# GRU over item sequences with a softmax classifier

A Trainium2 kernel in raw Bass, and a series of changes to it. Each change is traced through the code, then its result is given.

The kernel first projects every row of `emb` through `W`, stores the results in the DRAM tensor `table`, and adds a pad row that pins the update gate; the input has 512 rows of 200 steps and the classifier has 100 classes. The recurrence then runs 200 steps for two chains of 256 batch columns: the gpsimd engine gathers table rows into `ring`, and the tensor engine transposes them into PSUM and adds the products of `U_sb` and `h`. The scalar engine applies the sigmoids and the tanh, and the vector engine forms the reset term, the candidate input and the new `h`. Closing matmuls on `Wout_sb` write `bank[0]`, from which the vector and scalar engines compute a softmax. All order between engines and DMAs comes from explicit semaphores, and most of those in the recurrence are one per chain and counted by step.

## The inputs

The reference program's inputs, by name, type and shape:

~~~text
r_item_seq: int32 [512, 200]
L0_rec_emb: float32 [12500, 128]
L0_rec_W: float32 [128, 384]
L0_rec_U: float32 [128, 384]
L0_rec_b_i: float32 [384]
L0_rec_b_r: float32 [384]
L0_rec_Wout: float32 [128, 100]
L0_rec_bout: float32 [100]
~~~

## The kernel

This version passes the check below.

~~~python
from contextlib import ExitStack
import concourse.bass as bass
from concourse import mybir
F32 = mybir.dt.float32
I32 = mybir.dt.int32
ALU = mybir.AluOpType
ACT = mybir.ActivationFunctionType
AX = mybir.AxisListType
P = 128
BLOCKS = 4
CHAINS = 2
PER = BLOCKS // CHAINS
RING = 8
HALF = RING // 2
GROUP = 4
AHEAD = 4
PINNED = 1.0e30
def gru(nc: bass.Bass, item_seq, emb, W, U, b_i, b_r, Wout, bout, out):
    BATCH, STEPS = item_seq.shape
    ITEMS, D = emb.shape
    GATES = W.shape[1]
    CLASSES = Wout.shape[1]
    COLS = PER * P
    assert D == P and GATES == 3 * D and BATCH == BLOCKS * P and STEPS % RING == 0
    TURNS = STEPS // RING
    TILES = ITEMS // P
    REST = ITEMS - TILES * P
    GROUPS = TILES // GROUP
    assert TILES == GROUPS * GROUP + 1 and 0 < REST < P and GROUPS % AHEAD == 0
    table = nc.dram_tensor("table", [ITEMS + 1, GATES], F32, kind="Internal").ap()
    table_tiles = table[0:TILES * P, :].rearrange("(p j) n -> p j n", j=TILES)
    emb_tiles = emb[0:TILES * P, :].rearrange("(p j) d -> p j d", j=TILES)
    with ExitStack() as ctx:
        def sb(name, shape, dt=F32):
            return ctx.enter_context(nc.sbuf_tensor(name, shape, dt))
        def sem(name):
            return ctx.enter_context(nc.semaphore(name))
        def per_chain(name):
            return [sem(f"{name}{c}") for c in range(CHAINS)]
        emb_in = [sb(f"emb_in{q}", [P, GROUP * D]) for q in range(AHEAD)]
        emb_t = [sb(f"emb_t{p}", [P, GROUP * D]) for p in range(2)]
        proj = [sb(f"proj{p}", [P, GROUP, GATES]) for p in range(2)]
        ring = sb("ring", [P, RING, BLOCKS, GATES])
        seq = sb("seq", [P, BLOCKS, STEPS], I32)
        row_f = sb("row_f", [P, BLOCKS, STEPS])
        pad_f = sb("pad_f", [P, BLOCKS, STEPS])
        row_table = sb("row_table", [P, STEPS, BLOCKS], I32)
        row_now = sb("row_now", [P, 2, HALF * BLOCKS], I32)
        pad_row = sb("pad_row", [1, GATES])
        ident = sb("ident", [P, P])
        W_sb = sb("W_sb", [P, GATES])
        U_sb = sb("U_sb", [P, GATES])
        Wout_sb = sb("Wout_sb", [P, CLASSES])
        bout_sb = sb("bout_sb", [P, CLASSES])
        bi = sb("bi", [P, 3])
        br = sb("br", [P, 3])
        b_gates = sb("b_gates", [P, 2])
        b_keep = sb("b_keep", [P, 1])
        h = [sb(f"h{c}", [P, COLS]) for c in range(CHAINS)]
        r = [sb(f"r{c}", [P, COLS]) for c in range(CHAINS)]
        z = [sb(f"z{c}", [P, COLS]) for c in range(CHAINS)]
        one_z = [sb(f"one_z{c}", [P, COLS]) for c in range(CHAINS)]
        rh = [sb(f"rh{c}", [P, COLS]) for c in range(CHAINS)]
        pre = [sb(f"pre{c}", [P, COLS]) for c in range(CHAINS)]
        cand = [sb(f"cand{c}", [P, COLS]) for c in range(CHAINS)]
        zh = [sb(f"zh{c}", [P, COLS]) for c in range(CHAINS)]
        zc = [sb(f"zc{c}", [P, COLS]) for c in range(CHAINS)]
        logits = sb("logits", [P, BLOCKS, CLASSES])
        probs = sb("probs", [P, BLOCKS, CLASSES])
        top = sb("top", [P, BLOCKS])
        neg_top = sb("neg_top", [P, BLOCKS])
        total = sb("total", [P, BLOCKS])
        inv_total = sb("inv_total", [P, BLOCKS])
        bank = [ctx.enter_context(nc.psum_tensor(f"bank{i}", [P, 512], F32)) for i in range(8)]
        reset_bank = [bank[1], bank[5]]
        update_bank = [bank[2], bank[6]]
        cand_bank = [bank[3], bank[7]]
        emb_bank = bank[0:2]
        proj_bank = bank[2:6]
        s_seq = sem("seq_loaded")
        s_w = sem("W_loaded")
        s_params = sem("parameters_loaded")
        s_const = sem("constants_ready")
        s_ident0 = sem("ident_zeroed")
        s_ident = sem("ident_ready")
        s_idx = sem("index_steps")
        s_table_rows = sem("table_rows_ready")
        s_bias = sem("biases_ready")
        s_emb = [sem(f"emb_loaded{q}") for q in range(AHEAD)]
        s_embt = sem("emb_transposed")
        s_embc = sem("emb_t_copied")
        s_proj = sem("projected")
        s_pact = sem("proj_copied_scalar")
        s_pdve = sem("proj_copied_vector")
        s_store = [sem(f"table_stored{q}") for q in range(2)]
        s_padrow = sem("pad_row_stored")
        s_now = [sem(f"rows_staged{q}") for q in range(2)]
        s_slot = [per_chain(f"slot{s}_gathered") for s in range(RING)]
        s_free = per_chain("slots_free")
        s_paced = sem("gathers_paced")
        s_reset = per_chain("reset_summed")
        s_update = per_chain("update_summed")
        s_cand = per_chain("cand_summed")
        s_r = per_chain("r_ready")
        s_z = per_chain("z_ready")
        s_zz = per_chain("one_z_ready")
        s_rh = per_chain("rh_ready")
        s_pre = per_chain("pre_ready")
        s_tanh = per_chain("cand_ready")
        s_zc = per_chain("zc_ready")
        s_h = per_chain("h_ready")
        s_logit_ps = sem("logits_summed")
        s_logit = sem("logits_ready")
        s_top = sem("top_ready")
        s_ntop = sem("neg_top_ready")
        s_exp = sem("exp_ready")
        s_inv = sem("inv_ready")
        s_prob = sem("probs_ready")
        s_out = sem("out_stored")
        block = ctx.enter_context(nc.Block())
        def over_turns(eng, one_turn):
            one_turn(0)
            with eng.Fori(1, TURNS) as turn:
                one_turn(turn)
        def positive(x):
            return not isinstance(x, int) or x > 0
        def over_groups(eng, batch):
            batch(0)
            with eng.Fori(1, GROUPS // AHEAD - 1) as n:
                batch(n * AHEAD)
            batch(GROUPS - AHEAD)
        @block.sync
        def _(sp):
            def load_emb(g, q):
                sp.dma_start(emb_in[q][:, :].rearrange("p (j d) -> p j d", d=D),
                             emb_tiles[:, bass.ds(g * GROUP, GROUP), :]).then_inc(s_emb[q], 16)
            load_emb(0, 0)
            sp.dma_start(W_sb[:, :], W).then_inc(s_w, 16)
            for q in range(1, AHEAD):
                load_emb(q, q)
            sp.dma_start(seq[:, :, :], item_seq.rearrange("(k p) t -> p k t", p=P)).then_inc(s_seq, 16)
            for dst, src in ((U_sb, U), (bi, b_i), (br, b_r), (Wout_sb, Wout), (bout_sb, bout.partition_broadcast(P))):
                sp.dma_start(dst[:, :], src).then_inc(s_params, 16)
            sp.wait_ge(s_const, 1)
            sp.dma_start(table[ITEMS:ITEMS + 1, :], pad_row[:, :]).then_inc(s_padrow, 16)
            def store(g, p):
                sp.wait_ge(s_pact, (g + 1) * (GROUP // 2))
                sp.wait_ge(s_pdve, (g + 1) * (GROUP // 2))
                sp.dma_start(table_tiles[:, bass.ds(g * GROUP, GROUP), :], proj[p][:, :, :]).then_inc(s_store[p], 16)
            def batch(g):
                for q in range(AHEAD):
                    sp.wait_ge(s_embt, g + q + 1)
                    if not isinstance(g, int) or g + q + AHEAD < GROUPS:
                        load_emb(g + q + AHEAD, q)
                    elif g + q + AHEAD == GROUPS:
                        sp.dma_start(emb_in[0][:, 0:D], emb_tiles[:, TILES - 1, :]).then_inc(s_emb[0], 16)
                        sp.dma_start(emb_in[0][0:REST, D:2 * D], emb[TILES * P:ITEMS, :]).then_inc(s_emb[0], 16)
                    store(g + q, q % 2)
            over_groups(sp, batch)
            sp.wait_ge(s_pact, GROUPS * (GROUP // 2) + 1)
            sp.dma_start(table_tiles[:, TILES - 1, :], proj[0][:, 0, :]).then_inc(s_store[0], 16)
            sp.wait_ge(s_pdve, GROUPS * (GROUP // 2) + 1)
            sp.dma_start(table[TILES * P:ITEMS, :], proj[0][0:REST, 1, :]).then_inc(s_store[0], 16)
            def stage_rows(turn, q):
                sp.dma_start(row_now[:, q, :],
                             row_table[:, :, :].rearrange("p t k -> p (t k)")[
                                 :, bass.ds((turn * RING + q * HALF) * BLOCKS, HALF * BLOCKS)]
                             ).then_inc(s_now[q], 16)
            sp.wait_ge(s_table_rows, 1)
            stage_rows(0, 0)
            stage_rows(0, 1)
            with sp.Fori(1, TURNS) as turn:
                for q in range(2):
                    for s in range(q * HALF, (q + 1) * HALF):
                        for c in range(CHAINS):
                            sp.wait_ge(s_slot[s][c], turn * (16 * PER))
                    stage_rows(turn, q)
            sp.wait_ge(s_prob, BLOCKS)
            sp.dma_start(out.rearrange("(k p) n -> p k n", p=P), probs[:, :, :]).then_inc(s_out, 16)
            sp.wait_ge(s_out, 16)
        @block.gpsimd
        def _(pool):
            pool.memset(ident[:, :], 0.0).then_inc(s_ident0, 1)
            pool.wait_ge(s_ident0, 1)
            pool.affine_select(out=ident[:, :], in_=ident[:, :], compare_op=ALU.not_equal, fill=1.0,
                               base=0, pattern=[[-1, P]], channel_multiplier=1).then_inc(s_ident, 1)
            def gather(s, k, dst, src, rows):
                pool.indirect_dma_start(dst, None, src, bass.IndirectOffsetOnAxis(rows, 0)
                                        ).then_inc(s_slot[s][k // PER], 16)
            pool.wait_ge(s_store[0], 16 * (GROUPS // 2 + 2))
            pool.wait_ge(s_store[1], 16 * (GROUPS // 2))
            pool.wait_ge(s_padrow, 16)
            def one_turn(turn):
                for s in range(RING):
                    if s % HALF == 0:
                        pool.wait_ge(s_now[s // HALF], turn * 16 + 16)
                    for c in range(CHAINS):
                        if positive(turn):
                            pool.wait_ge(s_free[c], (turn - 1) * RING + s + 1)
                        pool.sem_inc(s_paced, 1)
                        for k in range(c * PER, (c + 1) * PER):
                            i = (s % HALF) * BLOCKS + k
                            gather(s, k, ring[:, s, k, :], table, row_now[:, s // HALF, i:i + 1])
            over_turns(pool, one_turn)
        @block.tensor
        def _(pe):
            def transpose_group(g, q, tiles=GROUP):
                if tiles == GROUP:
                    pe.wait_ge(s_emb[q], (g - q) * (16 // AHEAD) + 16)
                else:
                    pe.wait_ge(s_emb[q], 16 * (GROUPS // AHEAD + 2))
                if not isinstance(g, int) or g >= 2:
                    pe.wait_ge(s_embc, g - 1)
                for j in range(tiles):
                    n = P if tiles == GROUP or j == 0 else REST
                    last = pe.matmul(emb_bank[q % 2][:, j * P:j * P + n], emb_in[q][0:n, j * D:(j + 1) * D],
                                     ident[0:n, 0:n], start=(j == 0), stop=True, is_transpose=True,
                                     skip_group_check=True)
                last.then_inc(s_embt, 1)
            def project_group(g, p, tiles=GROUP):
                pe.wait_ge(s_embc, g + 1)
                for j in range(tiles):
                    n = P if tiles == GROUP or j == 0 else REST
                    if not isinstance(g, int) or g >= 1:
                        pe.wait_ge((s_pact, s_pdve)[j % 2], (g - 1) * (GROUP // 2) + j // 2 + 1)
                    pe.matmul(proj_bank[j][0:n, 0:GATES], emb_t[p][:, j * P:j * P + n], W_sb[:, :],
                              start=True, stop=True).then_inc(s_proj, 1)
            pe.wait_ge(s_ident, 1)
            transpose_group(0, 0)
            pe.wait_ge(s_w, 16)
            def batch(g):
                for q in range(AHEAD):
                    if isinstance(g, int) and g + q + 1 == GROUPS:
                        transpose_group(GROUPS, 0, 2)
                    else:
                        transpose_group(g + q + 1, (q + 1) % AHEAD)
                    project_group(g + q, q % 2)
            over_groups(pe, batch)
            project_group(GROUPS, 0, 2)
            def transpose_rows(turn, s, c):
                t = turn * RING + s
                pe.wait_ge(s_slot[s][c], (turn + 1) * (16 * PER))
                if positive(t):
                    pe.wait_ge(s_zz[c], t)
                    pe.wait_ge(s_pre[c], t)
                for dst, col, g in ((reset_bank[c], 0, 1), (cand_bank[c], COLS, 2), (update_bank[c], 0, 0)):
                    for b in range(PER):
                        last = pe.matmul(dst[:, col + b * P:col + (b + 1) * P],
                                         ring[:, s, c * PER + b, g * D:(g + 1) * D], ident[:, :],
                                         start=(b == 0), stop=False, is_transpose=True,
                                         skip_group_check=True)
                last.then_inc(s_free[c], 1)
            def recur(t, c):
                pe.wait_ge(s_h[c], t + 1)
                pe.matmul(reset_bank[c][:, 0:COLS], U_sb[:, D:2 * D], h[c][:, :], start=False,
                          stop=True, skip_group_check=True).then_inc(s_reset[c], 1)
                pe.matmul(cand_bank[c][:, 0:COLS], U_sb[:, 2 * D:3 * D], h[c][:, :], start=False,
                          stop=True, skip_group_check=True).then_inc(s_cand[c], 1)
                pe.matmul(update_bank[c][:, 0:COLS], U_sb[:, 0:D], h[c][:, :], start=False,
                          stop=True, skip_group_check=True).then_inc(s_update[c], 1)
            pe.wait_ge(s_pact, GROUPS * (GROUP // 2) + 1)
            pe.wait_ge(s_pdve, GROUPS * (GROUP // 2) + 1)
            pe.wait_ge(s_params, 16 * 5)
            def one_turn(turn):
                for s in range(RING):
                    for c in range(CHAINS):
                        transpose_rows(turn, s, c)
                        recur(turn * RING + s, c)
            over_turns(pe, one_turn)
            for k in range(BLOCKS):
                c, b = k // PER, k % PER
                if b == 0:
                    pe.wait_ge(s_h[c], STEPS + 1)
                last = pe.matmul(bank[0][:, k * CLASSES:(k + 1) * CLASSES], h[c][:, b * P:(b + 1) * P],
                                 Wout_sb[:, :], start=(k == 0), stop=True, skip_group_check=True)
            last.then_inc(s_logit_ps, 1)
        @block.scalar
        def _(act):
            def copy_proj(g, p, j):
                act.wait_ge(s_proj, g * GROUP + j + 1)
                if not isinstance(g, int) or g >= 2:
                    act.wait_ge(s_store[p], (g - p) * 8)
                act.copy(proj[p][:, j, :], proj_bank[j][:, 0:GATES]).then_inc(s_pact, 1)
            def batch(g):
                for q in range(AHEAD):
                    for j in range(0, GROUP, 2):
                        copy_proj(g + q, q % 2, j)
            over_groups(act, batch)
            copy_proj(GROUPS, 0, 0)
            def gates(t, c):
                act.wait_ge(s_reset[c], t + 1)
                act.activation(r[c][:, :], reset_bank[c][:, 0:COLS], ACT.Sigmoid,
                               bias=b_gates[:, 1:2]).then_inc(s_r[c], 1)
                act.wait_ge(s_update[c], t + 1)
                act.activation(z[c][:, :], update_bank[c][:, 0:COLS], ACT.Sigmoid,
                               bias=b_gates[:, 0:1]).then_inc(s_z[c], 1)
                act.activation(one_z[c][:, :], update_bank[c][:, 0:COLS], ACT.Sigmoid,
                               bias=b_keep[:, 0:1], scale=-1.0).then_inc(s_zz[c], 1)
            def candidate(t, c):
                act.wait_ge(s_pre[c], t + 1)
                act.activation(cand[c][:, :], pre[c][:, :], ACT.Tanh, bias=bi[:, 2:3]).then_inc(s_tanh[c], 1)
            act.wait_ge(s_bias, 1)
            def one_turn(turn):
                for s in range(RING):
                    for c in range(CHAINS):
                        gates(turn * RING + s, c)
                        candidate(turn * RING + s, c)
            over_turns(act, one_turn)
            act.wait_ge(s_ntop, 1)
            for k in range(BLOCKS):
                act.activation(probs[:, k, :], logits[:, k, :], ACT.Exp, bias=neg_top[:, k:k + 1],
                               accum_out=total[:, k:k + 1]).then_inc(s_exp, 1)
        @block.vector
        def _(dve):
            dve.memset(pad_row[:, :], 0.0).then_inc(s_idx, 1)
            for c in range(CHAINS):
                dve.memset(h[c][:, :], 0.0).then_inc(s_h[c], 1)
            dve.wait_ge(s_idx, 1)
            dve.memset(pad_row[:, 0:D], PINNED).then_inc(s_const, 1)
            dve.wait_ge(s_seq, 16)
            dve.tensor_scalar(row_f[:, :, :], seq[:, :, :], 0.0, float(ITEMS), ALU.is_lt, ALU.mult).then_inc(s_idx, 1)
            dve.wait_ge(s_idx, 2)
            dve.tensor_tensor(row_f[:, :, :], row_f[:, :, :], seq[:, :, :], ALU.add).then_inc(s_idx, 1)
            dve.wait_ge(s_idx, 3)
            dve.tensor_scalar(row_f[:, :, :], row_f[:, :, :], 0.0, float(ITEMS - 1), ALU.max, ALU.min).then_inc(s_idx, 1)
            dve.wait_ge(s_idx, 4)
            dve.tensor_scalar(pad_f[:, :, :], seq[:, :, :], 0.0, float(ITEMS), ALU.is_equal, ALU.mult).then_inc(s_idx, 1)
            dve.wait_ge(s_idx, 5)
            dve.tensor_tensor(row_table[:, :, :], row_f[:, :, :].rearrange("p k t -> p t k"),
                              pad_f[:, :, :].rearrange("p k t -> p t k"), ALU.add).then_inc(s_table_rows, 1)
            dve.wait_ge(s_params, 16 * 5)
            dve.tensor_tensor(b_gates[:, :], bi[:, 0:2], br[:, 0:2], ALU.add).then_inc(s_idx, 1)
            dve.wait_ge(s_idx, 6)
            dve.tensor_scalar(b_keep[:, :], b_gates[:, 0:1], -1.0, None, ALU.mult).then_inc(s_bias, 1)
            def copy_emb(g, p, cols=GROUP * P):
                dve.wait_ge(s_embt, g + 1)
                if not isinstance(g, int) or g >= 2:
                    dve.wait_ge(s_proj, (g - 1) * GROUP)
                dve.tensor_copy(emb_t[p][:, 0:cols], emb_bank[p][:, 0:cols]).then_inc(s_embc, 1)
            def copy_proj(g, p, j, n=P):
                dve.wait_ge(s_proj, g * GROUP + j + 1)
                if not isinstance(g, int) or g >= 2:
                    dve.wait_ge(s_store[p], (g - p) * 8)
                dve.tensor_copy(proj[p][0:n, j, :], proj_bank[j][0:n, 0:GATES]).then_inc(s_pdve, 1)
            copy_emb(0, 0)
            def batch(g):
                for q in range(AHEAD):
                    if isinstance(g, int) and g + q + 1 == GROUPS:
                        copy_emb(GROUPS, 0, P + REST)
                    else:
                        copy_emb(g + q + 1, (q + 1) % 2)
                    for j in range(1, GROUP, 2):
                        copy_proj(g + q, q % 2, j)
            over_groups(dve, batch)
            copy_proj(GROUPS, 0, 1, REST)
            def reset_h(t, c):
                dve.wait_ge(s_cand[c], t + 1)
                dve.wait_ge(s_r[c], t + 1)
                dve.scalar_tensor_tensor(out=rh[c][:, :], in0=cand_bank[c][:, 0:COLS],
                                         scalar=br[:, 2:3], in1=r[c][:, :], op0=ALU.add,
                                         op1=ALU.mult).then_inc(s_rh[c], 1)
            def add_x(t, c):
                dve.wait_ge(s_rh[c], t + 1)
                dve.tensor_tensor(pre[c][:, :], rh[c][:, :], cand_bank[c][:, COLS:2 * COLS],
                                  ALU.add).then_inc(s_pre[c], 1)
            def kept(t, c):
                dve.wait_ge(s_z[c], t + 1)
                dve.tensor_tensor(zh[c][:, :], z[c][:, :], h[c][:, :], ALU.mult)
            def added(t, c):
                dve.wait_ge(s_tanh[c], t + 1)
                dve.tensor_tensor(zc[c][:, :], one_z[c][:, :], cand[c][:, :], ALU.mult).then_inc(s_zc[c], 1)
            def new_h(t, c):
                dve.wait_ge(s_zc[c], t + 1)
                dve.tensor_tensor(h[c][:, :], zh[c][:, :], zc[c][:, :], ALU.add).then_inc(s_h[c], 1)
            def half_step(t, c, t_other):
                if t_other is not None:
                    added(t_other, 1 - c)
                reset_h(t, c)
                if t_other is not None:
                    new_h(t_other, 1 - c)
                add_x(t, c)
                kept(t, c)
            def one_turn(turn):
                for s in range(RING):
                    t = turn * RING + s
                    half_step(t, 0, t - 1 if positive(t) else None)
                    half_step(t, 1, t)
            over_turns(dve, one_turn)
            added(STEPS - 1, 1)
            new_h(STEPS - 1, 1)
            dve.wait_ge(s_logit_ps, 1)
            for k in range(BLOCKS):
                dve.tensor_tensor(logits[:, k, :], bank[0][:, k * CLASSES:(k + 1) * CLASSES],
                                  bout_sb[:, :], ALU.add).then_inc(s_logit, 1)
            dve.wait_ge(s_logit, BLOCKS)
            dve.tensor_reduce(top[:, :], logits[:, :, :], AX.X, ALU.max).then_inc(s_top, 1)
            dve.wait_ge(s_top, 1)
            dve.tensor_scalar(neg_top[:, :], top[:, :], -1.0, None, ALU.mult).then_inc(s_ntop, 1)
            dve.wait_ge(s_exp, BLOCKS)
            dve.reciprocal(inv_total[:, :], total[:, :]).then_inc(s_inv, 1)
            dve.wait_ge(s_inv, 1)
            for k in range(BLOCKS):
                dve.tensor_scalar(probs[:, k, :], probs[:, k, :], inv_total[:, k:k + 1], None,
                                  ALU.mult).then_inc(s_prob, 1)
_INS = ["r_item_seq", "L0_rec_emb", "L0_rec_W", "L0_rec_U", "L0_rec_b_i", "L0_rec_b_r", "L0_rec_Wout", "L0_rec_bout"]
def kernel(**inputs):
    import numpy as np
    import concourse.bacc as bacc
    from concourse.bass_utils import run_bass_kernel_spmd as run
    nc = bacc.Bacc("TRN2", target_bir_lowering=False, num_devices=1)
    arrays, args = {}, []
    for name in _INS:
        a = np.asarray(inputs[name])
        if name in ("L0_rec_b_i", "L0_rec_b_r"):
            a = a.reshape(3, -1).T
        a = np.ascontiguousarray(a)
        arrays[f"in_{name}"] = a
        args.append(nc.dram_tensor(f"in_{name}", a.shape, mybir.dt.from_np(a.dtype), kind="ExternalInput").ap())
    shape = (inputs["r_item_seq"].shape[0], inputs["L0_rec_Wout"].shape[1])
    out = nc.dram_tensor("out_probs", shape, F32, kind="ExternalOutput").ap()
    gru(nc, *args, out)
    return run(nc, [arrays], core_ids=[0]).results[0]["out_probs"]
~~~

## The check

Each version is built for the chip and then run in the instruction-level simulator with its race detector on. The run must end, and the outputs must be finite and agree with the reference within bounds. A version can fail by a data race (a PSUM bank conflict among them), a semaphore race, a deadlock, NaN or inf, wrong values, a read of memory that it has not written, or a refusal by the build. The simulator fills memory that was never written with NaN and refuses most reads of bytes that still belong to an earlier tile.

## Change 1, to the kernel above

~~~diff
--- before.py
+++ after.py
@@ -390,7 +390,7 @@
             new_h(STEPS - 1, 1)
             dve.wait_ge(s_logit_ps, 1)
             for k in range(BLOCKS):
-                dve.tensor_tensor(logits[:, k, :], bank[0][:, k * CLASSES:(k + 1) * CLASSES],
+                dve.tensor_tensor(logits[:, k, :], bank[7][:, k * CLASSES:(k + 1) * CLASSES],
                                   bout_sb[:, :], ALU.add).then_inc(s_logit, 1)
             dve.wait_ge(s_logit, BLOCKS)
             dve.tensor_reduce(top[:, :], logits[:, :, :], AX.X, ALU.max).then_inc(s_top, 1)
~~~

The vector engine's final additions of `bout_sb` take their first input from `bank[7]` instead of `bank[0]`, with the matmuls on `Wout_sb` left as they were. Two things are to be checked: whether the columns of `bank[7]` read into `logits` hold the products of `h` and `Wout_sb`, and whether the wait on `s_logit_ps` covers the last write to those columns.

The closing loop on the tensor engine writes `bank[0][:, k * CLASSES:(k + 1) * CLASSES]`, which is columns 0 to 399 of `bank[0]`. `bank[7]` is `cand_bank[1]`. For step 199 of chain 1 the transposes put candidate rows of `ring` into its columns 256 to 511, and `recur` puts the product of `U_sb[:, 2 * D:3 * D]` and `h[1]` into columns 0 to 255. No matmul on `Wout_sb` writes this bank. Its columns hold features on the partitions and batch rows along the free axis, so they are not logits.

`dve.wait_ge(s_logit_ps, 1)` waits for the last of the four matmuls on `Wout_sb`, which concern `bank[0]`. The last write to `bank[7]` is the candidate matmul of step 199, and the vector engine already waited for `s_cand[1]` at 200 in `reset_h`. The read is therefore ordered and finds finite numbers.

The softmax then runs over candidate terms: block 0 takes columns 0 to 99, and block 3 takes columns 300 to 399. `probs` comes out normalised but wrong.

Verdict: it gives wrong values.

Result: the version gave wrong values.

~~~text
output 0 (512, 100): relative error 1.062e-01 (under 2e-2 is asked for); farthest at (387, 13): 0.012880926951766014 for 0.008541836403310299
~~~

## Change 2, to the kernel above

~~~diff
--- before.py
+++ after.py
@@ -72,7 +72,7 @@
         total = sb("total", [P, BLOCKS])
         inv_total = sb("inv_total", [P, BLOCKS])
         bank = [ctx.enter_context(nc.psum_tensor(f"bank{i}", [P, 512], F32)) for i in range(8)]
-        reset_bank = [bank[1], bank[5]]
+        reset_bank = [[bank[0], bank[1]], [bank[4], bank[5]]]
         update_bank = [bank[2], bank[6]]
         cand_bank = [bank[3], bank[7]]
         emb_bank = bank[0:2]
@@ -98,7 +98,7 @@
         s_slot = [per_chain(f"slot{s}_gathered") for s in range(RING)]
         s_free = per_chain("slots_free")
         s_paced = sem("gathers_paced")
-        s_reset = per_chain("reset_summed")
+        s_reset = [[sem(f"reset_summed{c}{b}") for b in range(PER)] for c in range(CHAINS)]
         s_update = per_chain("update_summed")
         s_cand = per_chain("cand_summed")
         s_r = per_chain("r_ready")
@@ -243,17 +243,20 @@
                 if positive(t):
                     pe.wait_ge(s_zz[c], t)
                     pe.wait_ge(s_pre[c], t)
-                for dst, col, g in ((reset_bank[c], 0, 1), (cand_bank[c], COLS, 2), (update_bank[c], 0, 0)):
-                    for b in range(PER):
-                        last = pe.matmul(dst[:, col + b * P:col + (b + 1) * P],
-                                         ring[:, s, c * PER + b, g * D:(g + 1) * D], ident[:, :],
-                                         start=(b == 0), stop=False, is_transpose=True,
+                reset, update, cands = reset_bank[c], update_bank[c], cand_bank[c]
+                for b in range(PER):
+                    for dst, g, start in ((reset[b][:, 0:P], 1, True),
+                                          (cands[:, COLS + b * P:COLS + (b + 1) * P], 2, b == 0),
+                                          (update[:, b * P:(b + 1) * P], 0, b == 0)):
+                        last = pe.matmul(dst, ring[:, s, c * PER + b, g * D:(g + 1) * D], ident[:, :],
+                                         start=start, stop=False, is_transpose=True,
                                          skip_group_check=True)
                 last.then_inc(s_free[c], 1)
             def recur(t, c):
                 pe.wait_ge(s_h[c], t + 1)
-                pe.matmul(reset_bank[c][:, 0:COLS], U_sb[:, D:2 * D], h[c][:, :], start=False,
-                          stop=True, skip_group_check=True).then_inc(s_reset[c], 1)
+                for b in range(PER):
+                    pe.matmul(reset_bank[c][b][:, 0:P], U_sb[:, D:2 * D], h[c][:, b * P:(b + 1) * P],
+                              start=False, stop=True, skip_group_check=True).then_inc(s_reset[c][b], 1)
                 pe.matmul(cand_bank[c][:, 0:COLS], U_sb[:, 2 * D:3 * D], h[c][:, :], start=False,
                           stop=True, skip_group_check=True).then_inc(s_cand[c], 1)
                 pe.matmul(update_bank[c][:, 0:COLS], U_sb[:, 0:D], h[c][:, :], start=False,
@@ -288,9 +291,11 @@
             over_groups(act, batch)
             copy_proj(GROUPS, 0, 0)
             def gates(t, c):
-                act.wait_ge(s_reset[c], t + 1)
-                act.activation(r[c][:, :], reset_bank[c][:, 0:COLS], ACT.Sigmoid,
-                               bias=b_gates[:, 1:2]).then_inc(s_r[c], 1)
+                for b in range(PER):
+                    act.wait_ge(s_reset[c][b], t + 1)
+                    last = act.activation(r[c][:, b * P:(b + 1) * P], reset_bank[c][b][:, 0:P],
+                                          ACT.Sigmoid, bias=b_gates[:, 1:2])
+                last.then_inc(s_r[c], 1)
                 act.wait_ge(s_update[c], t + 1)
                 act.activation(z[c][:, :], update_bank[c][:, 0:COLS], ACT.Sigmoid,
                                bias=b_gates[:, 0:1]).then_inc(s_z[c], 1)
~~~

Each chain's reset sum is split by block into two banks and two semaphores, and `gates` runs one sigmoid per block. Two things are to be checked: whether all earlier readers of `bank[0]` and `bank[4]` have finished before `transpose_rows` writes them, and whether one increment of `s_r[c]`, on the last sigmoid, covers both halves of `r[c]` for `reset_h`.

`bank[0]` is `emb_bank[0]` in the table phase, read by `copy_emb`, which raises `s_embc` to GROUPS + 1; `project_group(GROUPS, 0, 2)` waits for that count. `bank[4]` is `proj_bank[2]`, read by the scalar engine's `copy_proj`, and `pe.wait_ge(s_pact, GROUPS * (GROUP // 2) + 1)` waits for all of those copies. Both waits precede `over_turns(pe, one_turn)`. In later steps the wait on `s_zz[c]` names `one_z`, which follows both sigmoids on the scalar engine. The closing matmuls into `bank[0]` wait for `s_h[0]` at 201, behind the last `reset_h` and its wait on `s_r[0]`.

Each `s_reset[c][b]` rises once per step, matching `t + 1`. The sigmoids fill columns 0 to 127 and 128 to 255 of `r[c]`. The Trainium skill's page on PSUM calls ScalarE's queue strict FIFO and says that an attached increment fires on completion, so the second sigmoid's increment stands behind both halves.

Each `reset[b]` transpose has `start` True in its own bank, and the block's matmul adds to those columns.

Verdict: it passes the check.

Result: the version passed the check.

## Change 3, to the kernel above

~~~diff
--- before.py
+++ after.py
@@ -271,7 +271,7 @@
                 c, b = k // PER, k % PER
                 if b == 0:
                     pe.wait_ge(s_h[c], STEPS + 1)
-                last = pe.matmul(bank[0][:, k * CLASSES:(k + 1) * CLASSES], h[c][:, b * P:(b + 1) * P],
+                last = pe.matmul(bank[7][:, k * CLASSES:(k + 1) * CLASSES], h[c][:, b * P:(b + 1) * P],
                                  Wout_sb[:, :], start=(k == 0), stop=True, skip_group_check=True)
             last.then_inc(s_logit_ps, 1)
         @block.scalar
~~~

The closing matmuls on `Wout_sb` write their products into `bank[7]` instead of `bank[0]`, and the vector engine's additions into `logits` are unchanged. Two things are to be checked: whether the last reads of `cand_bank[1]` by `reset_h` and `add_x` are finished before the first of these matmuls, and whether the bank read into `logits` is the bank that they write.

At step 199 the vector engine runs `half_step(t, 1, t)`, whose order is `added` for chain 0, `reset_h` for chain 1, `new_h` for chain 0, `add_x` for chain 1, then `kept`. `new_h` for chain 0 raises `s_h[0]` to 201. The tensor engine's matmul for `k` = 0 waits only for that count, `pe.wait_ge(s_h[c], STEPS + 1)` with `c` = 0. `reset_h` stands before that increment, but `add_x` stands after it and reads `cand_bank[1][:, COLS:2 * COLS]`, which is `bank[7]`. The wait on `s_h[1]` comes only at `k` = 2, and the last wait on `s_pre[1]` asked for 199, not 200.

So the first matmul may write columns 0 to 99 of `bank[7]` while `add_x` reads columns 256 to 511. The Trainium skill's page on PSUM counts two engines in one bank and quadrant as a collision even at disjoint columns, so a chip is harmed too.

The additions into `logits` still read `bank[0]`, which holds old embedding transposes. That second fault comes later, behind `s_logit_ps`.

Verdict: it fails with a data race.

Result: the version failed with a data race.

~~~text
PsumBankConflict: PSUM bank conflict (core 0): PE WRITE(bank7) and the earlier DVE READ(bank7) both use PSUM bank 7, partitions 0-31, and nothing orders them: the earlier instruction is DVE instruction #2082 and engine PE is only synchronized with DVE instructions through #2081. Two engines may not access one 2048-byte PSUM bank within the same 32-partition quadrant at the same time, reads included and whether or not their bytes overlap (here partitions 0-127 on DVE and 0-127 on PE): the bank is one single-ported RAM per partition and the hardware does not arbitrate. On trn2 the NEFF runs to completion and NRT reports TRAINIUM_NC_ERROR_TYPE_PSUM_COLLISION (NRT_EXEC_COMPLETED_WITH_ERR, code 1004), a colliding read can return corrupted data and a colliding Activation or DVE write is mostly dropped; measured for every pairing of a PE write, an Activation read or write and a DVE read or write in one block, clean across quadrants and across banks. Order the two with a semaphore wait, or put them on different banks. (neuron-cc's scheduler fences such pairs, in a pass concourse does not run; Tile serializes the accesses to each PSUM bank.)
[cut]
~~~

## Change 4, to the kernel above

~~~diff
--- before.py
+++ after.py
@@ -2,6 +2,7 @@
 import concourse.bass as bass
 from concourse import mybir
 F32 = mybir.dt.float32
+BF16 = mybir.dt.bfloat16
 I32 = mybir.dt.int32
 ALU = mybir.AluOpType
 ACT = mybir.ActivationFunctionType
@@ -10,7 +11,7 @@
 BLOCKS = 4
 CHAINS = 2
 PER = BLOCKS // CHAINS
-RING = 8
+RING = 20
 HALF = RING // 2
 GROUP = 4
 AHEAD = 4
@@ -37,10 +38,11 @@
             return ctx.enter_context(nc.semaphore(name))
         def per_chain(name):
             return [sem(f"{name}{c}") for c in range(CHAINS)]
-        emb_in = [sb(f"emb_in{q}", [P, GROUP * D]) for q in range(AHEAD)]
-        emb_t = [sb(f"emb_t{p}", [P, GROUP * D]) for p in range(2)]
-        proj = [sb(f"proj{p}", [P, GROUP, GATES]) for p in range(2)]
+        raw = sb("raw", [P, RING, BLOCKS, D])
         ring = sb("ring", [P, RING, BLOCKS, GATES])
+        emb_in = [ring[:, q, :, :].rearrange("p a b -> p (a b)")[:, 0:GROUP * D] for q in range(AHEAD)]
+        emb_t = [ring[:, AHEAD + q, :, :].rearrange("p a b -> p (a b)")[:, 0:GROUP * D] for q in range(2)]
+        proj = [ring[:, AHEAD + 2 + q, :, :] for q in range(2)]
         seq = sb("seq", [P, BLOCKS, STEPS], I32)
         row_f = sb("row_f", [P, BLOCKS, STEPS])
         pad_f = sb("pad_f", [P, BLOCKS, STEPS])
~~~

`RING` grows from 8 to 20, `emb_in`, `emb_t` and `proj` become views of the first eight `ring` slots, and `raw` and `BF16` are added without a use. Two things are to be checked: whether every table-phase access to those views is ordered before the gathers that write the same slots, and whether a `RING` of 20 divides `STEPS` with all buffers fitting in SBUF.

`emb_in` occupies `ring` slots 0 to 3, `emb_t` slots 4 and 5, and `proj` slots 6 and 7, so no two views overlap. Before any gather, gpsimd waits for `s_store[0]` at 16 * (GROUPS // 2 + 2) and `s_store[1]` at 16 * (GROUPS // 2), the totals of all stores out of `proj`. Those stores waited for every copy through `s_pact` and `s_pdve`, and the copies for every projection through `s_proj`. The projections of group `g` read `emb_t` after `s_embc` reached `g + 1`, the copies into `emb_t` waited for `s_embt`, and the transposes for the loads on `s_emb`. Every access to the views ends before the gathers.

`STEPS` is 200, so `RING` = 20 gives 10 turns and `HALF` = 10. `row_now` halves hold 40 indices, and `i` stays below 40. Per partition, `ring` takes 122,880 bytes, `raw` 40,960, the per-chain tensors 18,432, the four index arrays 12,800 and the rest about 9,500. The sum is near 204,600, below the about 208 KiB that the Trainium skill's SBUF page gives as usable.

Verdict: it passes the check.

Result: the version passed the check.
